# A change to a kernel

A Trainium2 kernel in Tile for eight cores. Each change is traced through the code before it is run; then its result is given, and at the end why.

## The inputs

From the reference program:

~~~python
kernel_name = 'mk_cond_resid_d2_seqx_r2_f672d7'
_drawn_inputs = setup_float32
def setup_float32(seed: int=0):
    np.random.seed(seed)
    _w = jnp.asarray
    def _rec_inputs():
        import jax
        import jax.numpy as jnp
        _rk = jax.random.key(0)
        x = -0.000125 + 0.9999 * jax.random.normal(jax.random.fold_in(_rk, 1), (16, 512, 512), jnp.float32)
        _lenS = 512 - jax.random.randint(jax.random.fold_in(_rk, 7), (16,), 0, max(1, 512 // 4) + 1, jnp.int32)
        _lenS2 = 512 - jax.random.randint(jax.random.fold_in(_rk, 8), (16,), 0, max(1, 512 // 4) + 1, jnp.int32)
        cond_1024 = -0.00493535 + 1.00056 * jax.random.normal(jax.random.fold_in(_rk, 11), (16, 512), jnp.float32)
        return (x, cond_1024)
    x, cond_1024 = _rec_inputs()
    def _L0_cond_setup():
        import jax, jax.numpy as jnp
        import numpy as np
        import math
        N, T, D, H = (64, 256, 512, 512)
        key = jax.random.key(0)
        k1, k2, k3, k4 = jax.random.split(key, 4)
        x = jax.random.normal(k1, (N, T, D), dtype=jnp.float32)
        h0 = jax.random.normal(k2, (N, H), dtype=jnp.float32)
        Wx = jax.random.normal(k3, (D, 4 * H), dtype=jnp.float32) / math.sqrt(D)
        Wh = jax.random.normal(k4, (H, 4 * H), dtype=jnp.float32) / math.sqrt(H)
        b = jnp.zeros((4 * H,), dtype=jnp.float32)
        return {'x': x, 'h0': h0, 'Wx': Wx, 'Wh': Wh, 'b': b}
    _L0_cond_all = _L0_cond_setup()
    _L0_cond_in = {k: v for k, v in _L0_cond_all.items() if k in ('Wx', 'Wh', 'b')}
    del _L0_cond_all
    def _L1_cond_setup():
        import jax, jax.numpy as jnp
        import numpy as np
        N, T, D, H = (128, 256, 512, 512)
        key = jax.random.key(0)
        k1, k2, k3, k4 = jax.random.split(key, 4)
        x = jax.random.normal(k1, (N, T, D), dtype=jnp.float32)
        h0 = jax.random.normal(k2, (N, H), dtype=jnp.float32)
        Wx = jax.random.normal(k3, (D, H), dtype=jnp.float32) / np.sqrt(D)
        Wh = jax.random.normal(k4, (H, H), dtype=jnp.float32) / np.sqrt(H)
        b = jnp.zeros((H,), dtype=jnp.float32)
        return {'x': x, 'h0': h0, 'Wx': Wx, 'Wh': Wh, 'b': b}
    _L1_cond_all = _L1_cond_setup()
    _L1_cond_in = {k: v for k, v in _L1_cond_all.items() if k in ('Wx', 'Wh', 'b')}
    del _L1_cond_all
    return {'x': x, 'cond_1024': cond_1024, 'L0_cond_Wx': _L0_cond_in['Wx'], 'L0_cond_Wh': _L0_cond_in['Wh'], 'L0_cond_b': _L0_cond_in['b'], 'L1_cond_Wx': _L1_cond_in['Wx'], 'L1_cond_Wh': _L1_cond_in['Wh'], 'L1_cond_b': _L1_cond_in['b']}
def setup_float32(seed=0):
    import zlib
    import numpy as np
    out = dict(_drawn_inputs(seed))
    spreads = {'L0_cond_b': (0.0, 0.1), 'L1_cond_b': (0.0, 0.1)}
    factors = {}
    for name, (base, spread) in spreads.items():
        noise = np.random.default_rng([zlib.crc32(name.encode()), seed]).standard_normal(out[name].shape)
        drawn = base * np.exp(spread * noise) if base else spread * noise
        out[name] = jnp.asarray(drawn.astype(out[name].dtype))
    for name, factor in factors.items():
        out[name] = (out[name] * factor).astype(out[name].dtype)
    return out
def setup_inputs():
    return {k: jnp.asarray(v).astype(jnp.bfloat16) for k, v in setup_float32(0).items()}
~~~

## The kernel

This version passes the check below.

~~~python
import concourse.bass as bass
import concourse.tile as tile
from concourse import mybir
from concourse.kernels.custom_comms.operand import get_peer_info
from concourse.libnrt import ArmIdentity
from concourse.masks import make_identity
AF = mybir.ActivationFunctionType
ALU = mybir.AluOpType
BF = mybir.dt.bfloat16
F32 = mybir.dt.float32
NB = 4
T = 512
XB = 32
NXB = T // XB
GROUPS = [32] * 14 + [16] * 3 + [8, 4, 4]
START = [sum(GROUPS[:i]) for i in range(len(GROUPS))]
NG = len(GROUPS)
NSB = 4
XCHUNKS = [(1, 4), (4, 8), (8, 12), (12, 16)]
ORDER = [
    ("g", 0, 2, 0), ("f", 0, 0, 0), ("f", 0, 2, 0), ("g", 0, 1, 0), ("g", 0, 0, 0), ("B", 0, 1, 0), ("f", 0, 1, 0),
    ("f", 2, 2, 0), ("B", 0, 3, 0), ("f", 2, 1, 0), ("g", 2, 2, 0), ("f", 2, 0, 0), ("g", 2, 0, 0), ("f", 0, 3, 0),
    ("f", 1, 3, 0), ("f", 1, 0, 0), ("f", 1, 2, 0), ("g", 1, 2, 0), ("f", 3, 0, 0), ("g", 2, 1, 0), ("f", 3, 2, 0),
    ("g", 3, 0, 0), ("g", 1, 0, 0), ("f", 3, 1, 0), ("g", 3, 2, 0), ("f", 1, 1, 0), ("g", 1, 1, 0), ("f", 2, 3, 0),
    ("g", 3, 1, 0), ("f", 3, 3, 0), ("o", 1, 0, 0), ("A", 0, 3, 0), ("o", 2, 0, 0), ("o", 0, 0, 0), ("o", 3, 0, 0),
    ("g", 0, 3, 0), ("g", 2, 3, 0), ("g", 1, 3, 0), ("g", 3, 3, 0), ("o", 0, 2, 0), ("o", 3, 2, 0), ("o", 2, 2, 0),
    ("o", 1, 2, 0), ("A", 0, 0, 1), ("o", 1, 1, 0), ("o", 0, 1, 0), ("o", 3, 1, 0), ("o", 2, 1, 0), ("o", 2, 3, 0),
    ("o", 1, 3, 0), ("o", 3, 3, 0), ("A", 0, 1, 1), ("B", 0, 0, 1), ("o", 0, 3, 0), ("A", 0, 2, 1), ("B", 0, 2, 1),
]
ACT_ORDER = [
    ("Ao", 3, -1), ("T", 3, -1), ("Af", 0, 0), ("Af", 2, 0), ("Ag", 0, 0), ("Ag", 2, 0), ("Af", 1, 0),
    ("Ag", 1, 0), ("Af", 3, 0), ("Ao", 0, 0), ("T", 0, 0), ("T", 2, 0), ("Ag", 3, 0), ("Ao", 2, 0),
    ("T", 1, 0), ("Ao", 1, 0),
]
DVE_ORDER = [
    ("H", 1, -1), ("H", 3, -1), ("M", 0, 0), ("M", 2, 0), ("S", 0, 0), ("S", 2, 0), ("M", 1, 0),
    ("M", 3, 0), ("S", 1, 0), ("H", 0, 0), ("S", 3, 0), ("H", 2, 0),
]
SLOT = {"g": 0, "i": 1, "f": 2, "o": 3}
RG = 16
COL = {"i": 0, "f": 512, "o": 1024, "g": 1536}
ARMS = 128
def input_shard_spec():
    return {
        "x": (("core_b", "hbm"), None, None),
        "cond_1024": (("core_b", "hbm"), None),
    }
class Streams:
    def __init__(self, tc, tag, engines):
        self.engines = engines
        self.sem = {e: tc.alloc_semaphore(f"{tag}_{e}") for e in engines}
        self.sems = list(self.sem.values())
        self.total = {}
        self.by = {}
        self.pos = {}
        self.ops = {e: [] for e in engines}
    def add(self, e, key, waits, fn, signal=True, sem=None, n=None):
        op = {"waits": waits, "fn": fn, "sem": None, "know": None}
        if signal:
            s = sem or self.sem[e]
            self.total[s] = self.total.get(s, 0) + 1
            self.by.setdefault(s, []).append(op)
            self.pos[key] = (s, n or self.total[s])
            op["sem"] = s
            op["n"] = n or self.total[s]
        self.ops[e].append(op)
    def reduce(self):
        at = {e: 0 for e in self.engines}
        know = {e: {} for e in self.engines}
        fired = {}
        makers = {}
        for s, ops in self.by.items():
            for op in ops:
                makers.setdefault((s, op["n"]), []).append(op)
        moved = True
        while moved:
            moved = False
            for e in self.engines:
                while at[e] < len(self.ops[e]):
                    op = self.ops[e][at[e]]
                    need = {}
                    for key in op["waits"]:
                        s, n = key[1:] if key[0] == "ext" else self.pos.get(key, (None, 0))
                        if n > 0:
                            need[s] = max(n, need.get(s, 0))
                    if any(s in self.total and fired.get(s, 0) < n for s, n in need.items()):
                        break
                    k = know[e]
                    new = {s: n for s, n in need.items() if n > k.get(s, 0)}
                    told = {}
                    for s, n in new.items():
                        for m in makers.get((s, n), []):
                            for s2, n2 in m["know"].items():
                                if s2 != s:
                                    told[s2] = max(n2, told.get(s2, 0))
                    op["need"] = [(s, n) for s, n in new.items() if told.get(s, 0) < n]
                    for s, n in list(new.items()) + list(told.items()):
                        k[s] = max(n, k.get(s, 0))
                    op["know"] = dict(k)
                    if op["sem"] is not None:
                        fired[op["sem"]] = fired.get(op["sem"], 0) + 1
                    at[e] += 1
                    moved = True
        assert all(at[e] == len(self.ops[e]) for e in self.engines), "the static orders deadlock"
    def emit(self, e):
        eng = self.engines[e]
        rank = {self.sem[o]: i for i, o in enumerate(("act", "pe", "dve"))}
        rank[self.sem[e]] = -1
        for op in self.ops[e]:
            items = sorted(op["need"], key=lambda it: rank.get(it[0], -2))
            for sem, n in items[:-1]:
                eng.wait_ge(sem, n)
            ins = op["fn"]()
            if items:
                ins.wait_op(items[-1][0], items[-1][1], "sem-ge")
            if op["sem"] is not None:
                ins.then_inc(op["sem"], 1)
def kernel(tc, ins, outs):
    nc = tc.nc
    pe, act, dve, pool, sp = nc.tensor, nc.scalar, nc.vector, nc.gpsimd, nc.sync
    out = outs[0]
    pid = nc.partition_id()
    with tc.sbuf_pool(name="sb", bufs=1) as sb, tc.psum_pool(name="ps", bufs=1) as ps, \
            tc.tile_pool(name="dram", bufs=1, space=bass.MemoryType.DRAM) as dr:
        Wh0 = sb.tile([128, 4, 2048], BF, name="Wh0")
        Wx0 = sb.tile([128, 4, 2048], BF, name="Wx0")
        Wh1 = sb.tile([128, 4, 512], BF, name="Wh1")
        Wx1 = sb.tile([128, 4, 512], BF, name="Wx1")
        ident = sb.tile([128, 128], BF, name="ident")
        ones = sb.tile([128, 128], BF, name="ones")
        b1m = sb.tile([128, 512], BF, name="b1m")
        b0r = sb.tile([16, 128], BF, name="b0r")
        b0f = sb.tile([128, 16], F32, name="b0f")
        c0r = sb.tile([NB, 512], BF, name="c0r")
        c0T = sb.tile([128, 4, NB], BF, name="c0T")
        xs0 = sb.tile([128, 512], BF, name="xs0")
        xs = sb.tile([128, NXB, 512], BF, name="xs")
        xT0 = sb.tile([128, 4, NB, XB], BF, name="xT0")
        xT = sb.tile([128, NXB, 4, NB, XB], BF, name="xT")
        xW = sb.tile([128, T, 4, 16], BF, name="xW")
        Ht = sb.tile([128, T * 16], BF, name="Ht")
        x1 = [sb.tile([128, 32, 16], BF, name=f"x1_{i}") for i in range(2)]
        h1 = [sb.tile([128, 32, 16], BF, name=f"h1_{i}") for i in range(2)]
        y = [sb.tile([128, 4, NB, 32], BF, name=f"y_{i}") for i in range(2)]
        yt = [sb.tile([4 * n, 512], BF, name=f"yt{g}") for g, n in enumerate(GROUPS)]
        gath = [dr.tile([3, 4 * n, 512], BF, name=f"gath{g}") if g < NG - NSB else sb.tile([4 * n, 3, 512], BF, name=f"gath{g}")
                for g, n in enumerate(GROUPS)]
        GI = [[sb.tile([128, 24], F32, name=f"GI{j}{p}") for p in range(2)] for j in range(4)]
        FO = [[sb.tile([128, 2 * NB], F32, name=f"FO{j}{p}") for p in range(2)] for j in range(4)]
        Ct = [[sb.tile([128, 12], F32, name=f"C{j}{p}") for p in range(2)] for j in range(4)]
        Tt = [[sb.tile([128, NB], F32, name=f"T{j}{p}") for p in range(2)] for j in range(4)]
        zero = sb.tile([128, 512], BF, name="zero")
        B = [ps.tile([128, 512], F32, name=f"B{i}") for i in range(8)]
        for b in range(NB):
            act.dma_start(out=xs0[b * XB:(b + 1) * XB, :], in_=ins["x"][b, 0:XB, :])
        Wx_v = ins["L0_cond_Wx"][:, :].rearrange("(k p) c -> p k c", p=128)
        Wh_v = ins["L0_cond_Wh"][:, :].rearrange("(k p) c -> p k c", p=128)
        for q in range(4):
            sp.dma_start(out=Wx0[:, q, :], in_=Wx_v[:, q, :])
        act.dma_start(out=b0r[:], in_=ins["L0_cond_b"][:].rearrange("(m p) -> m p", p=128))
        act.dma_start(out=c0r[:], in_=ins["cond_1024"][:, :])
        for q in range(4):
            sp.dma_start(out=Wh0[:, q, :], in_=Wh_v[:, q, :])
        make_identity(nc, ident[:])
        for j in range(4):
            for p in range(2):
                dve.memset(Ct[j][p][:], 0.0)
                dve.memset(GI[j][p][:], 0.0)
                dve.memset(GI[j][p][:].rearrange("p (d b three) -> p d b three", d=2, three=3)[:, 0, :, 1], 1.0)
                dve.memset(GI[j][p][:].rearrange("p (d b three) -> p d b three", d=2, three=3)[:, 1, :, 0], 1.0)
        pool.memset(ones[:], 1.0)
        pool.memset(b1m[:], 0.0)
        pool.memset(zero[:], 0.0)
        for g in range(NG):
            pool.memset(yt[g][:], 0.0)
        pe.matmul(B[6][:, 0:16], b0r[:], ident[0:16, 0:16], start=True, stop=True)
        dve.tensor_copy(b0f[:], B[6][:, 0:16])
        dve.tensor_scalar_mul(b0f[:, 0:4], b0f[:, 0:4], 0.5)
        for k in range(4):
            pe.matmul(B[5][:, k * NB:(k + 1) * NB], c0r[:, k * 128:(k + 1) * 128], ident[0:NB, 0:NB], start=True, stop=True)
        dve.tensor_copy(c0T[:], B[5][:, 0:16].rearrange("p (k b) -> p k b", k=4))
        for k in range(4):
            pe.matmul(B[4][:, k * 128:(k + 1) * 128], xs0[:, k * 128:(k + 1) * 128], ident[:], start=True, stop=True)
        dve.tensor_copy(xT0[:].rearrange("p k b t -> p (k b t)"), B[4][:])
        def project(src, j, n):
            g = "ifog"[n // 4]
            k = n % 4
            c = COL[g] + j * 128
            return pe.matmul(B[j][:, n // 4 * 128:(n // 4 + 1) * 128], Wx0[:, k, c:c + 128],
                             src[:, k, :, :].rearrange("p b t -> p (b t)"), start=(k == 0), stop=(k == 3))
        def evacuate(eng, blk, j, gi):
            g = "ifog"[gi]
            dst = xW[:, blk * XB:(blk + 1) * XB, j, SLOT[g] * NB:(SLOT[g] + 1) * NB].rearrange("p t b -> p b t")
            src = B[j][:, gi * 128:(gi + 1) * 128].rearrange("p (b t) -> p b t", b=NB)
            bias = b0f[:, gi * 4 + j:gi * 4 + j + 1]
            half = 0.5 if g == "i" else 1.0
            if eng is act:
                return act.activation(dst, src, AF.Identity, bias=bias, scale=half)
            return dve.tensor_scalar(dst, src, half, bias, ALU.mult, ALU.add)
        for j in range(4):
            for n in range(16):
                project(xT0, j, n)
            for gi in range(4):
                evacuate(act if j % 2 == 0 else dve, 0, j, gi)
        for k in range(4):
            dve.tensor_scalar_mul(Wh0[:, k, 0:512], Wh0[:, k, 0:512], 0.5)
        l0 = Streams(tc, "l0", {"pe": pe, "act": act, "dve": dve})
        both = [tc.alloc_semaphore(f"both{j}") for j in range(4)]
        l1 = Streams(tc, "l1", {"pe": pe, "act": act, "dve": dve})
        fin = tc.alloc_semaphore("fin")
        outsem = tc.alloc_semaphore("outsem")
        sent = tc.alloc_semaphore("sent")
        zsem = tc.alloc_semaphore("zsem")
        xsem = [tc.alloc_semaphore(f"xsem{i}") for i in range(len(XCHUNKS))]
        wsem = tc.alloc_semaphore("wsem")
        xwsem = [None] + [tc.alloc_semaphore(f"xwsem{i}") for i in range(1, NXB)]
        hsem = [tc.alloc_semaphore(f"hsem{g}") for g in range(NG)]
        gsem = [tc.alloc_semaphore(f"gsem{g}") for g in range(NG)]
        at = {}
        for k in range(ARMS):
            arm = ArmIdentity(k, n=ARMS)
            at[arm.logical] = arm.pa
        PAIR, GATHER = 8, 16
        def hid(t, k):
            if t < 0:
                return c0T[:, k, :]
            return Ht[:, t * 16 + k * NB:t * 16 + (k + 1) * NB]
        def group(m, t):
            lo = t - (t - 2 * m) % RG
            return max(lo, 0), min(lo + RG, T)
        left = {}
        def l0_pe(ty, k, j, t):
            m = j if ty in "gA" else 4 + j
            lo, hi = group(m, t)
            bank = B[m]
            if ty in "AB":
                if t == lo:
                    free = ("Ag", j, t - 1) if ty == "A" else ("Ao", j, t - 1)
                    s0 = 0 if ty == "A" else 2 * NB
                    arrived = [("ext", xwsem[blk], PAIR) for blk in range(lo // XB, (hi - 1) // XB + 1) if blk > 0]
                    l0.add("pe", ("A", m, t), [free] + arrived, lambda: pe.matmul(
                        bank[:, 0:(hi - lo) * 2 * NB], ident[:], xW[:, lo:hi, j, s0:s0 + 2 * NB], start=True, stop=False, skip_group_check=True), signal=False)
                return
            free = {"g": ("Ag", j, t - 1), "f": ("Ao", j, t - 1), "o": ("Af", j, t)}[ty]
            left[(ty, j, t)] = left.get((ty, j, t), 0) + 1
            last = left[(ty, j, t)] == 4
            gates = {"g": "gi", "f": "f", "o": "o"}[ty]
            for n, g in enumerate(gates):
                c = COL[g] + j * 128
                d = ((t - lo) * 2 + SLOT[g] % 2) * NB
                fin_mm = last and n == len(gates) - 1
                end = fin_mm and t == hi - 1 and ty != "f"
                l0.add("pe", ("P" + ty, j, t), [("H", k, t - 1), free], lambda d=d, c=c, end=end: pe.matmul(
                    bank[:, d:d + NB], Wh0[:, k, c:c + 128], hid(t - 1, k), start=False, stop=end, skip_group_check=True), signal=fin_mm)
        def l0_ew(kind, j, t):
            p, q = t % 2, (t + 1) % 2
            gi = GI[j][p][:]
            by3 = gi.rearrange("p (d b three) -> p d b three", d=2, three=3)
            C3 = Ct[j][p][:].rearrange("p (b three) -> p b three", three=3)[:, :, 2]
            Cp = Ct[j][q][:].rearrange("p (b three) -> p b three", three=3)[:, :, 2]
            F, O, TT = FO[j][p][:, 0:NB], FO[j][p][:, NB:2 * NB], Tt[j][p]
            dg = (t - group(j, t)[0]) * 2 * NB
            df = (t - group(4 + j, t)[0]) * 2 * NB
            if kind == "Ag":
                dst = bass.AP(gi.tensor, gi.offset + 2, [gi.ap[0], [11, 2], [3, NB]])
                l0.add("act", (kind, j, t), [("Pg", j, t)], lambda: act.activation(
                    dst, B[j][:, dg:dg + 2 * NB].rearrange("p (d b) -> p d b", d=2), AF.Tanh), sem=both[j], n=2 * t + 2)
            elif kind == "Af":
                l0.add("act", (kind, j, t), [("Pf", j, t)], lambda: act.activation(F, B[4 + j][:, df:df + NB], AF.Sigmoid))
            elif kind == "Ao":
                l0.add("act", (kind, j, t), [("Po", j, t)], lambda: act.activation(O, B[4 + j][:, df + NB:df + 2 * NB], AF.Sigmoid))
            elif kind == "T":
                l0.add("act", (kind, j, t), [("S", j, t)], lambda: act.activation(TT[:], C3, AF.Tanh, scale=0.5))
            elif kind == "M":
                l0.add("dve", (kind, j, t), [("Af", j, t)], lambda: dve.tensor_tensor(by3[:, 1, :, 2], F, Cp, ALU.mult), sem=both[j], n=2 * t + 2)
            elif kind == "S":
                l0.add("dve", (kind, j, t), [("M", j, t), ("Ag", j, t)], lambda: dve.tensor_tensor_scan(
                    Ct[j][p][:], gi[:, 0:12], gi[:, 12:24], 0.0, ALU.mult, ALU.add))
            elif kind == "H":
                l0.add("dve", (kind, j, t), [("T", j, t), ("Ao", j, t)], lambda: dve.tensor_tensor(hid(t, j), O, TT[:], ALU.mult))
        for n in range(-2, T + 2):
            for ty, k, j, off in ORDER:
                if 0 <= n + off < T:
                    l0_pe(ty, k, j, n + off)
            for kind, j, off in ACT_ORDER + DVE_ORDER:
                if 0 <= n + off < T:
                    l0_ew(kind, j, n + off)
        for blk in range(NXB):
            ch = next((i for i, (lo, hi) in enumerate(XCHUNKS) if lo <= blk < hi), None)
            if ch is None:
                l1.add("act", ("tc", 0), [], lambda: act.copy(
                    xT[:, 0].rearrange("p k b t -> p (k b t)"), xT0[:].rearrange("p k b t -> p (k b t)")))
                continue
            bank = B[4 + blk % 2]
            for k in range(4):
                l1.add("pe", ("tp", blk), [("ext", xsem[ch], 64), ("tc", blk - 2)], lambda bank=bank, k=k, blk=blk: pe.matmul(
                    bank[:, k * 128:(k + 1) * 128], xs[:, blk, k * 128:(k + 1) * 128], ident[:], start=True, stop=True), signal=(k == 3))
            l1.add("dve", ("tc", blk), [("tp", blk)], lambda bank=bank, blk=blk: dve.tensor_copy(
                xT[:, blk].rearrange("p k b t -> p (k b t)"), bank[:]))
            for j in range(4):
                for n in range(16):
                    l1.add("pe", ("pp", blk, j), [("tc", blk), ("ev", blk - 1, j)], lambda blk=blk, j=j, n=n: project(xT[:, blk], j, n),
                           signal=(n == 15))
                e = "act" if j % 2 == 0 else "dve"
                for gi in range(4):
                    l1.add(e, ("ev", blk, j), [("pp", blk, j)], lambda e=e, blk=blk, j=j, gi=gi: evacuate(act if e == "act" else dve, blk, j, gi),
                           signal=(gi == 3))
        R = [B[0], B[1]]
        Y = [B[2], B[3]]
        for g, (t0, G) in enumerate(zip(START, GROUPS)):
            blk, tb = divmod(t0, XB)
            xg, hc, hp, yg, bank, Yb = x1[g % 2], h1[g % 2], h1[(g + 1) % 2], y[g % 2], R[g % 2], Y[g % 2]
            hl = GROUPS[g - 1] - 1
            l1.add("dve", ("x1", g), [("ext", hsem[g], PAIR), ("pr", g - 2), ("y", g - 2), ("tc", 0)],
                   lambda xg=xg, blk=blk, tb=tb, t0=t0, G=G: dve.tensor_tensor(
                       xg[:, 0:G, :].rearrange("p t (k b) -> p t k b", k=4),
                       Ht[:, t0 * 16:(t0 + G) * 16].rearrange("p (t k b) -> p t k b", k=4, b=NB),
                       xT[:, blk, :, :, tb:tb + G].rearrange("p k b t -> p t k b"), ALU.add))
            o4 = [bank[:, 0:G * 16].rearrange("p (t c) -> p t c", c=16)[:, :, j * NB:(j + 1) * NB] for j in range(4)]
            for j in range(4):
                l1.add("pe", None, [("h", START[g - 1] - 1 if g > 0 else -1), ("ext", wsem, 48), ("ev", NXB - 1, 2), ("ev", NXB - 1, 3)],
                       lambda o=o4[j], j=j, G=G: pe.matmul(
                           o, b1m[:, j * 128:(j + 1) * 128], ones[:, 0:G * NB].rearrange("p (t b) -> p t b", b=NB),
                           start=(j == 0), stop=False, skip_group_check=True), signal=False)
            for j in range(4):
                for k in range(4):
                    l1.add("pe", ("pr", g), [("x1", g)], lambda o=o4[j], j=j, k=k, xg=xg, G=G: pe.matmul(
                        o, Wx1[:, k, j * 128:(j + 1) * 128], xg[:, 0:G, k * NB:(k + 1) * NB],
                        start=False, stop=False, skip_group_check=True), signal=(j == 3 and k == 3))
            for tl in range(G):
                t = t0 + tl
                for j in range(4):
                    for k in range(4):
                        def mm(j=j, k=k, tl=tl, t=t, G=G, bank=bank, hc=hc, hp=hp, hl=hl):
                            if t == 0:
                                rhs = c0T[:, k, :]
                            elif tl == 0:
                                rhs = hp[:, hl, k * NB:(k + 1) * NB]
                            else:
                                rhs = hc[:, tl - 1, k * NB:(k + 1) * NB]
                            return pe.matmul(bank[:, tl * 16 + j * NB:tl * 16 + (j + 1) * NB], Wh1[:, k, j * 128:(j + 1) * 128], rhs,
                                             start=False, stop=(tl == G - 1 and j == 3 and k == 3), skip_group_check=True)
                        l1.add("pe", ("r", t), [("h", t - 1)], mm, signal=(j == 3 and k == 3))
                l1.add("act", ("h", t), [("r", t), ("y", g - 2)], lambda tl=tl, bank=bank, hc=hc: act.activation(
                    hc[:, tl, :], bank[:, tl * 16:(tl + 1) * 16], AF.Tanh))
            l1.add("dve", ("y", g), [("h", t0 + G - 1), ("tr", g - 2)], lambda yg=yg, xg=xg, hc=hc, G=G: dve.tensor_tensor(
                yg[:].rearrange("p k b t -> p k (b t)")[:, :, 0:NB * G].rearrange("p k (b t) -> p t k b", b=NB),
                xg[:, 0:G, :].rearrange("p t (k b) -> p t k b", k=4),
                hc[:, 0:G, :].rearrange("p t (k b) -> p t k b", k=4), ALU.add))
            for k in range(4):
                l1.add("pe", ("tr", g), [("y", g), ("cp", g - 2)], lambda yg=yg, k=k, G=G, Yb=Yb: pe.matmul(
                    Yb[0:NB * G, k * 128:(k + 1) * 128], yg[:, k].rearrange("p b t -> p (b t)")[:, 0:NB * G], ident[:],
                    start=True, stop=True, skip_group_check=True), signal=(k == 3))
            l1.add("dve", ("cp", g), [("tr", g)], lambda g=g, G=G, Yb=Yb: dve.tensor_copy(yt[g][:], Yb[0:NB * G, :]))
        rest = [zero, Wh0, Wx0, Wh1, Wx1, ident, ones, b1m, b0f, c0T, xs, xT0, xT, xW, Ht] + x1 + h1 + y + B
        for j in range(4):
            for p in range(2):
                rest += [GI[j][p], FO[j][p], Ct[j][p], Tt[j][p]]
        done = {(fin, 5): rest}
        for g in range(NG):
            done[(outsem, g + 1)] = [yt[g], gath[g]]
        l0.reduce()
        l1.reduce()
        with tc.tile_critical(done=done):
            for name, eng in (("pe", pe), ("act", act), ("dve", dve)):
                with eng.If(pid >= 4):
                    l0.emit(name)
                with eng.If(pid < 4):
                    l1.emit(name)
                eng.drain().then_inc(fin, 1)
            for i, (lo, hi) in enumerate(XCHUNKS):
                for b in range(NB):
                    sp.dma_start(out=xs[b * XB:(b + 1) * XB, lo:hi, :],
                                 in_=ins["x"][b, lo * XB:hi * XB, :].rearrange("(n t) d -> t n d", t=XB)).then_inc(xsem[i], 16)
                if i == 0:
                    sp.dma_start(out=Wx1[:], in_=ins["L1_cond_Wx"][:, :].rearrange("(k p) c -> p k c", p=128)).then_inc(wsem, 16)
                    sp.dma_start(out=Wh1[:], in_=ins["L1_cond_Wh"][:, :].rearrange("(k p) c -> p k c", p=128)).then_inc(wsem, 16)
                    sp.dma_start(out=b1m[0:1, :], in_=ins["L1_cond_b"][:].unsqueeze(0)).then_inc(wsem, 16)
            for s, n in [(q, 64) for q in xsem] + [(wsem, 48)]:
                sp.wait_ge(s, n)
            sp.drain().then_inc(fin, 1)
            for arm in pool.switch_core_id(n=ARMS):
                rank = arm.logical % 8
                chip = arm.logical - rank
                def send(dst, src, sem, to, engines):
                    peer = get_peer_info(arm.pa, at[chip + to])
                    mask = peer.peer_dma_mask
                    assert mask.bit_count() == engines, (arm, to, hex(mask))
                    pool.remote_dma(dst, src, remote_sem=sem, local_sem=sent, pid=peer.peer_pid,
                                    routing_id=peer.peer_routing_id, dma_engine_mask=mask)
                    return engines
                def clear():
                    for g in range(NG - NSB, NG):
                        pool.memset(gath[g][:], 0.0)
                    for g in range(NG - NSB):
                        pool.dma_start(out=gath[g][:].rearrange("r p d -> p r d"),
                                       in_=zero[0:4 * GROUPS[g], :].unsqueeze(1).to_broadcast([4 * GROUPS[g], 3, 512])).then_inc(zsem, 16)
                    pool.wait_ge(zsem, 16 * (NG - NSB))
                    pool.drain()
                total = 0
                if rank >= 4:
                    clear()
                    pool.sem_inc(outsem, NG)
                    for g, (t0, G) in enumerate(zip(START, GROUPS)):
                        pool.wait_ge(l0.sem["dve"], max(l0.pos[("H", k, t0 + G - 1)][1] for k in range(4)))
                        sl = Ht[:, t0 * 16:(t0 + G) * 16]
                        total += send(sl, sl, hsem[g], rank - 4, PAIR)
                else:
                    for blk in range(1, NXB):
                        pool.wait_ge(l1.sem["act"], l1.pos[("ev", blk, 2)][1])
                        pool.wait_ge(l1.sem["dve"], l1.pos[("ev", blk, 3)][1])
                        sl = xW[:, blk * XB:(blk + 1) * XB].rearrange("p t j c -> p (t j c)")
                        total += send(sl, sl, xwsem[blk], rank + 4, PAIR)
                    if rank > 0:
                        clear()
                    for g in range(NG):
                        pool.wait_ge(l1.sem["dve"], l1.pos[("cp", g)][1])
                        if rank == 0:
                            pool.wait_ge(gsem[g], 3 * GATHER)
                        else:
                            dst = gath[g][rank - 1] if g < NG - NSB else gath[g][:, rank - 1]
                            total += send(dst, yt[g][:], gsem[g], 0, GATHER)
                        pool.sem_inc(outsem, 1)
                if total:
                    pool.wait_ge(sent, total)
            pool.drain().then_inc(fin, 1)
        for g, (t0, G) in enumerate(zip(START, GROUPS)):
            for b in range(NB):
                sp.dma_start(out=out[b, t0:t0 + G, :], in_=yt[g][b * G:(b + 1) * G, :])
            if g < NG - NSB:
                sp.dma_start(out=out[4:16, t0:t0 + G, :], in_=gath[g][:].rearrange("r (b t) d -> (r b) t d", b=NB))
            else:
                for b in range(NB):
                    sp.dma_start(out=out[4:16, t0:t0 + G, :].rearrange("(r b) t d -> b t r d", b=NB)[b], in_=gath[g][b * G:(b + 1) * G])
~~~

## The check

Each version is built for the chip and then run in the instruction-level simulator with its race detector on. The run must end, and the outputs must be finite and agree with the reference within bounds. A version can fail by a data race, a semaphore race, a deadlock, NaN or inf, wrong values, a read of memory that it has not written, or a refusal by the build. The simulator fills memory that was never written with NaN and refuses most reads of bytes that still belong to an earlier tile. Tile gives a tile its slot at its first write; tiles of one tag take their slots in the order in which the code first writes them, while other ready work may be reordered; a deadlock over slots is found when the kernel is built. The race detector takes semaphore waits and drains, with what follows from them, as order. Queue order serves between TensorE's matmuls and transposes, except in the row-tile case below; on another engine it does not order a compute instruction's write after an earlier compute instruction's read, whatever the distance. It also counts as data races, when nothing orders them, two engines on one PSUM bank and 32-partition quadrant, reads included; two matmuls from different row tiles of one tiling mode into one bank and quadrant; and two Pool instructions in which different Q7 cores both read or both write the same 16 partitions, the cores being counted from each operand's start partition. A wait on an engine's compute instruction covers its earlier compute instructions. Most reads of SBUF or PSUM bytes last written under another tensor's name are refused, padding included.

## Change 1, to the kernel above

~~~diff
--- before.py
+++ after.py
@@ -18,26 +18,26 @@
 NSB = 4
 XCHUNKS = [(1, 4), (4, 8), (8, 12), (12, 16)]
 ORDER = [
-    ("g", 0, 2, 0), ("f", 0, 0, 0), ("f", 0, 2, 0), ("g", 0, 1, 0), ("g", 0, 0, 0), ("B", 0, 1, 0), ("f", 0, 1, 0),
-    ("f", 2, 2, 0), ("B", 0, 3, 0), ("f", 2, 1, 0), ("g", 2, 2, 0), ("f", 2, 0, 0), ("g", 2, 0, 0), ("f", 0, 3, 0),
-    ("f", 1, 3, 0), ("f", 1, 0, 0), ("f", 1, 2, 0), ("g", 1, 2, 0), ("f", 3, 0, 0), ("g", 2, 1, 0), ("f", 3, 2, 0),
-    ("g", 3, 0, 0), ("g", 1, 0, 0), ("f", 3, 1, 0), ("g", 3, 2, 0), ("f", 1, 1, 0), ("g", 1, 1, 0), ("f", 2, 3, 0),
-    ("g", 3, 1, 0), ("f", 3, 3, 0), ("o", 1, 0, 0), ("A", 0, 3, 0), ("o", 2, 0, 0), ("o", 0, 0, 0), ("o", 3, 0, 0),
-    ("g", 0, 3, 0), ("g", 2, 3, 0), ("g", 1, 3, 0), ("g", 3, 3, 0), ("o", 0, 2, 0), ("o", 3, 2, 0), ("o", 2, 2, 0),
-    ("o", 1, 2, 0), ("A", 0, 0, 1), ("o", 1, 1, 0), ("o", 0, 1, 0), ("o", 3, 1, 0), ("o", 2, 1, 0), ("o", 2, 3, 0),
-    ("o", 1, 3, 0), ("o", 3, 3, 0), ("A", 0, 1, 1), ("B", 0, 0, 1), ("o", 0, 3, 0), ("A", 0, 2, 1), ("B", 0, 2, 1),
+    ("B", 0, 3, 0), ("g", 3, 1, 0), ("g", 3, 2, 0), ("f", 3, 3, 0), ("g", 3, 3, 0), ("B", 0, 2, 0), ("f", 3, 2, 0),
+    ("B", 0, 1, 0), ("f", 3, 1, 0), ("g", 2, 3, 0), ("g", 2, 2, 0), ("f", 2, 2, 0), ("g", 2, 1, 0), ("f", 1, 1, 0),
+    ("B", 0, 0, 0), ("f", 1, 2, 0), ("f", 3, 0, 0), ("f", 2, 3, 0), ("f", 2, 1, 0), ("A", 0, 0, 0), ("f", 1, 3, 0),
+    ("f", 0, 3, 0), ("g", 0, 2, 0), ("f", 0, 2, 0), ("g", 0, 3, 0), ("g", 1, 3, 0), ("g", 0, 1, 0), ("g", 1, 2, 0),
+    ("f", 1, 0, 0), ("f", 0, 1, 0), ("f", 0, 0, 0), ("g", 1, 1, 0), ("f", 2, 0, 0), ("o", 0, 3, 0), ("o", 2, 3, 0),
+    ("o", 1, 3, 0), ("o", 3, 3, 0), ("g", 3, 0, 0), ("o", 1, 2, 0), ("g", 2, 0, 0), ("g", 0, 0, 0), ("g", 1, 0, 0),
+    ("o", 3, 2, 0), ("o", 0, 2, 0), ("o", 2, 2, 0), ("o", 3, 1, 0), ("o", 1, 1, 0), ("o", 0, 0, 0), ("o", 2, 1, 0),
+    ("A", 0, 3, 1), ("o", 0, 1, 0), ("A", 0, 2, 1), ("o", 1, 0, 0), ("o", 3, 0, 0), ("A", 0, 1, 1), ("o", 2, 0, 0),
 ]
 ACT_ORDER = [
-    ("Ao", 3, -1), ("T", 3, -1), ("Af", 0, 0), ("Af", 2, 0), ("Ag", 0, 0), ("Ag", 2, 0), ("Af", 1, 0),
-    ("Ag", 1, 0), ("Af", 3, 0), ("Ao", 0, 0), ("T", 0, 0), ("T", 2, 0), ("Ag", 3, 0), ("Ao", 2, 0),
-    ("T", 1, 0), ("Ao", 1, 0),
+    ("T", 1, -1), ("Ao", 1, -1), ("Ao", 0, -1), ("T", 0, -1), ("Af", 3, 0), ("Af", 2, 0), ("Ag", 3, 0),
+    ("Ag", 2, 0), ("Af", 1, 0), ("Ag", 1, 0), ("Af", 0, 0), ("Ao", 3, 0), ("T", 3, 0), ("T", 2, 0),
+    ("Ag", 0, 0), ("Ao", 2, 0),
 ]
 DVE_ORDER = [
-    ("H", 1, -1), ("H", 3, -1), ("M", 0, 0), ("M", 2, 0), ("S", 0, 0), ("S", 2, 0), ("M", 1, 0),
-    ("M", 3, 0), ("S", 1, 0), ("H", 0, 0), ("S", 3, 0), ("H", 2, 0),
+    ("S", 0, -1), ("H", 2, -1), ("H", 1, -1), ("H", 0, -1), ("M", 3, 0), ("M", 2, 0), ("S", 3, 0),
+    ("S", 2, 0), ("M", 1, 0), ("M", 0, 0), ("S", 1, 0), ("H", 3, 0),
 ]
 SLOT = {"g": 0, "i": 1, "f": 2, "o": 3}
-RG = 16
+RG = 4
 COL = {"i": 0, "f": 512, "o": 1024, "g": 1536}
 ARMS = 128
 def input_shard_spec():
@@ -226,7 +226,7 @@
                 return c0T[:, k, :]
             return Ht[:, t * 16 + k * NB:t * 16 + (k + 1) * NB]
         def group(m, t):
-            lo = t - (t - 2 * m) % RG
+            lo = t - (t - m * RG // 8) % RG
             return max(lo, 0), min(lo + RG, T)
         left = {}
         def l0_pe(ty, k, j, t):
~~~

### Trace

1. Hunks in order. ORDER, ACT_ORDER and DVE_ORDER are replaced: the same kinds of entry in another sequence and with other offsets, touching PSUM B[0..7], GI, FO, Ct, Tt, Ht and the semaphores of `l0` and `both[j]`. `RG` goes from 16 to 4, which sets the columns used per bank. In `group`, `2 * m` becomes `m * RG // 8`.

2. Does ORDER still hold every entry? Eight rows of seven make 56.
 - f: (3,3),(3,2),(3,1),(2,2),(1,1),(1,2),(3,0),(2,3),(2,1),(1,3),(0,3),(0,2),(1,0),(0,1),(0,0),(2,0), sixteen distinct.
 - g: (3,1),(3,2),(3,3),(2,3),(2,2),(2,1),(0,2),(0,3),(1,3),(0,1),(1,2),(1,1),(3,0),(2,0),(0,0),(1,0), sixteen.
 - o: (0,3),(2,3),(1,3),(3,3),(1,2),(3,2),(0,2),(2,2),(3,1),(1,1),(0,0),(2,1),(0,1),(1,0),(3,0),(2,0), sixteen.
 - A: j=0 at offset 0, and j=3,2,1 at offset 1. B: all four at offset 0.

 The counter `left[(ty, j, t)] == 4` thus reaches its signal for every j and t. ACT_ORDER has four each of Af, Ag, Ao and T; DVE_ORDER has four each of M, S and H. `range(-2, T + 2)` covers offsets -1 and 1: A(1,0) comes at n=-1 and H(0,511) at n=512.

3. Group arithmetic. `m * 4 // 8` gives 0,0,1,1,2,2,3,3 for m=0..7. For m=2, t=0: (0-1)%4=3, lo=-3, returned as (0, 1). At t=1, (1,5). For m=6, t=0: (0-3)%4=1, lo=-1, returned (0,3); t=2 gives lo=-1 again; t=3 gives (3,7). A middle trip, m=2, t=31: (30)%4=2, lo=29, hi=33. The last, m=2, t=511: (510)%4=2, lo=509, hi=512. Each group is contiguous and its first step satisfies `t == lo`, so no step lacks its preload. Columns: at most 4·8=32 of 512; `d` tops out at (3·2+1)·4=28, width 4. `dg` and `df` use the same `group`, so reader and writer agree.

4. Does a preload read xW before it arrives? The waits cover `range(lo // XB, (hi - 1) // XB + 1)`. For 29..33 that is blocks 0 and 1, and xwsem[1] is waited for at 8, its full PAIR. Groups inside a block wait on that block too. Block 0 was evacuated before the critical section.

5. Does each start=True come before its accumulations and after the last ones? The PSUM page of the Trainium skill says that the clear covers the whole 2 KiB bank on the written quadrants, so a late A would destroy sums.
 - A(0) is entry 20; the first g with j=0 is (3,0), entry 38, and in the previous iteration the last was (1,0). Good.
 - A(3), A(2) and A(1) at offset 1 come at entries 50, 52, 55, after all g for j=3, 2 and 1 of step t, and before those of t+1.
 - B(3) entry 1 before f(3,3) entry 4; B(2) 6 before 7; B(1) 8 before 9; B(0) 15 before 17. All o of step t-1 lie in the previous iteration.

 TensorE queue order holds these.

6. PSUM conflicts between PE and ACT. In bank j, Ag(j,t) waits for `("Pg", j, t)`, the last g write. The next writes are A(j,t+1) and g(j,t+1), both waiting for `("Ag", j, t)`. In bank 4+j, Af(j,t) waits for Pf; the next write is o(j,t), which has `("Af", j, t)` as `free`. That needs every f of j before any o of j: the last f, (2,0), is entry 33 and the first o is entry 34. After Po, Ao reads, and B or f of t+1 wait for Ao(j,t). Does Ao's wait cover Af's read? Af(1) and Af(0) are in iteration t while Ao(1) and Ao(0) are at iteration t+1; Af(3), Af(2) precede Ao(3), Ao(2). Besides, o had waited for Af.

7. Could the static orders deadlock? `reduce` would assert. Step t by hand, with step t-1's iteration done on all engines.
 - ACT starts with T1(t-1), needing S1(t-1), done; Ao1 and Ao0 need Po of t-1, done on PE; T0(t-1) needs S0(t-1).
 - DVE starts with S0(t-1), needing Ag0(t-1), the last but one of ACT's previous iteration, and M0(t-1). Then H2 (T2, Ao2 done), H1, H0.
 - H3(t-1) ended DVE's previous iteration. PE starts with B3 and k=3 matmuls, then B1 needs Ao1(t-1), available without PE. B0 needs Ao0(t-1). The k=2,1,0 matmuls get H2, H1, H0. All f finish at entry 33.
 - o(0,3) needs Af3(t), whose Pf3 is entry 22. o(1,2) needs Af2. o(3,1) needs Af1, behind Ag3 and Ag2, whose last g are entries 26 and 28. o(0,0) needs Af0, behind Ag1, whose last g is entry 32.
 - A3(t+1) waits for both[3], hence also M3(t): DVE's first op after H0(t-1), needing Af3. A2 and A1 likewise need M2, M1.
 - ACT then takes Ao3 (Po3, entry 37), T3 (S3 from M3, Ag3), T2 (S2), Ag0 (Pg0, entry 42), Ao2 (entry 45). DVE takes M1, M0, S1, H3(t).

 No cycle. PE never waits for something later in its own list.

8. Semaphore `both[j]`: Ag and M each add one and the target is 2t+2. Could M(j,t+1) meet it while Ag(j,t) is outstanding? M(j,t+1) needs Af(j,t+1), Pf(j,t+1), which includes the f with k=j waiting for H(j,t), then T(j,t), then S(j,t), which waits for both of step t. Ag(j,t+1) passes through Pg and H(j,t) the same way. So the two increments of a step close before the next begin, and the moved S0(-1) does not loosen this, since H0 comes after it.

9. Reuse of the two-deep buffers. Does M(j,t+2) overwrite GI while S(j,t) reads? M(j,t+2) follows Af, Pf, H(j,t+1), a DVE completion after S(j,t). Ct: S(j,t+2) overwrites what T(j,t) and M(j,t+1) read; H(j,t) waited on T(j,t), and S(j,t+1) waited on M(j,t+1), both upstream of M(j,t+2). F is read by M(j,t), upstream of H(j,t); O and Tt are read by H(j,t), upstream of any ACT op of t+1 for that j that waits on PE. M(0,t) reads Ct from S(0,t-1), now the first DVE entry of the same iteration: Af0(t) needs Pf0(t), which needs H0(t-1), T0(t-1), S0(t-1). This is semaphore order, not queue order alone.

10. Sends of Ht: `max(l0.pos[("H", k, t0 + G - 1)][1] for k in range(4))` recomputes positions; H0 is now the maximum, and DVE's count reaching it covers H3, H2, H1. Operand legality: preloads shrink from N=128 to at most 32, down to [128,1,8] at the first step for m=2 and 3; the kind of operand is unchanged. The `stop` lands on the last g or o of t=hi-1 and the next write is a start. `both` values and counter totals are unchanged.

11. Weighing: every step closed. The riskiest place is the preload start=True that now comes every four steps, with A at offset 1 amid the o matmuls; `free = ("Ag", j, t - 1) if ty == "A" else ("Ao", j, t - 1)` together with the entry order closes it. The next is S0 carried into the next iteration, closed by H0's chain through T0. The forecast is a pass.

Verdict before the run: it passes the check (chance of passing: 93 in 100).

### Result

The version passed the check.

## Why change 1 passed

A near version failed with a data race:

~~~text
concourse.bass_interp.WorkerRaceCondition: Worker process crashed during simulation: 5 (exit code 1), 6 (exit code 1), 7 (exit code 1), 8 (exit code 1)
Worker 5 raised bass_rust.RaceCondition: Single-core race (core 4)
WRITE(T10_198) without proper synchronization with prior op WRITE(T10_198) which is Activation instruction #27, but this WRITE is only synchronized with Activation instructions through #21.
Prior Instruction I-43929 : ACT Activation wait:S[l0_dve]>=3 out=[dt.float32@T10_198_set:[[4, 128], [1, 4]]] in=[dt.float32@C10_190_set+2:[[12, 128], [3, 4]], 0, 0.5, 0] func=ActivationFunctionType.Tanh  update:S[l0_act]++1 layer=timed_kernel
[cut]
~~~

From that version to this one:

~~~diff
--- before.py
+++ after.py
@@ -31,5 +31,5 @@
     ("T", 1, -1), ("Ao", 1, -1), ("Ao", 0, -1), ("T", 0, -1), ("Af", 3, 0), ("Af", 2, 0), ("Ag", 3, 0),
     ("Ag", 2, 0), ("Af", 1, 0), ("Ag", 1, 0), ("Af", 0, 0), ("Ao", 3, 0), ("T", 3, 0), ("T", 2, 0),
-    ("Ag", 0, 0), ("Ao", 2, 0), ("T", 1, 0),
+    ("Ag", 0, 0), ("Ao", 2, 0),
 ]
 DVE_ORDER = [
~~~

The order lists could most easily break by emitting a key twice or dropping one, because offsets 0 and -1 name the same step from neighbouring iterations. The near version lists `("T", 1, 0)` at the end of `ACT_ORDER` and also `("T", 1, -1)` at its head. Step 0 of j=1 is then emitted by n=0 and again by n=1, both writing `Tt[1][0]`.

The message shows the prior write: Tanh on `C10` with scale 0.5, output `T10`, `wait:S[l0_dve]>=3`. By `DVE_ORDER` the l0_dve counts at n=0 are S3=1, S2=2, S1=3, so this is T(1,0). The later write is not printed, but its bound of #21 names it. If T(1,0) is #27, then Af(0,0), six entries earlier, is #21, the last Activation instruction that a wait on S(1,0) covers, through M(0,0). T(1,2) would be ordered after later ones, so the later write is the copy from `("T", 1, -1)`. Its `("S", j, t)` wait is already in `know`, so `reduce` drops it, and nothing waits on the first copy. The deciding rule comes from the message: a second write on Activation is not ordered by the queue.

In the passing version T occurs once per j. The next write of `Tt[1][0]` is T(1,2), reached through H(1,0), whose waits are `("T", j, t), ("Ao", j, t)`, then H(1,1), Pf, Af, M and S of step 2. So T(1,0) has completed before it.

On a chip. No chip run of this version is shown, and a pass in the simulator leaves that open.

The trace in hindsight. The forecast was right. Step 2 decided it: "ACT_ORDER has four each of Af, Ag, Ao and T" is the count the near version breaks with five T entries. Step 9 supplies the order between rewrites of `Tt` two steps apart, through H. Recounted: the 56 entries, the group bounds, entry positions and PSUM columns all hold. None rests on left-out lines. The pass agrees with the closed doubts on the preload clears, the static-order deadlock and the carried S0, in the simulator only.

To carry over, for software-pipelined order lists with step offsets: when they are rewritten, check that each entry, its offset aside, occurs exactly once across all offsets: a duplicate at offset -1 of an entry at offset 0 re-emits the same write one iteration later, and here its wait is dropped as already known.
